# A change to a kernel

A Trainium2 kernel in raw Bass. Each change is traced through the code before it is run; then its result is given, and at the end why.

## The inputs

The reference program's inputs, by name, type and shape:

~~~text
x: float32 [32, 64, 256]
ctx_2048: float32 [32, 64, 256]
mask_BxS2_bf1: bool [32, 64]
L0_xattn_ln1_w: float32 [256]
L0_xattn_ln1_b: float32 [256]
L0_xattn_q_w: float32 [256, 256]
L0_xattn_q_b: float32 [256]
L0_xattn_k_w: float32 [256, 256]
L0_xattn_k_b: float32 [256]
L0_xattn_v_w: float32 [256, 256]
L0_xattn_v_b: float32 [256]
L0_xattn_cproj_w: float32 [256, 256]
L0_xattn_cproj_b: float32 [256]
L0_xattn_ln2_w: float32 [256]
L0_xattn_ln2_b: float32 [256]
L0_xattn_fc_w: float32 [256, 1024]
L0_xattn_fc_b: float32 [1024]
L0_xattn_proj_w: float32 [1024, 256]
L0_xattn_proj_b: float32 [256]
~~~

## The kernel

This version passes the check below. Parts that the changes do not touch are left out, as marked.

~~~python
from contextlib import ExitStack
import numpy as np
import concourse.bass as bass
from concourse import mybir
F32 = mybir.dt.float32
F32R = mybir.dt.float32r
BF16 = mybir.dt.bfloat16
U8 = mybir.dt.uint8
ALU = mybir.AluOpType
ACT = mybir.ActivationFunctionType
AX = mybir.AxisListType
P = 128
B, S, D, H = 32, 64, 256, 16
HD = D // H
INNER = 4 * D
N = B * S
KC = D // P
MB = INNER // P
GT = 256
TT = GT // P
G = N // GT
# ... lines 22 to 25 left out
MASKED = -(2.0 ** 100)
PARTS = 3
Q_SLOTS = (0, 0, 0, 1, 1, 2)
K_SLOTS = (0, 1, 2, 0, 1, 0)
MASK_ROW = HD * len(Q_SLOTS)
# ... lines 31 to 37 stand in the diff
def head_pos(h):
    return (h % 8) * 2 + h // 8
class Group:
    def __init__(self, j, c):
        self.j, self.c = j, c
        self.slot = c % 2
    def count(self, per_group, k=0):
        const = per_group * self.c + k
        if isinstance(self.j, int):
            return 2 * per_group * self.j + const
        return self.j * (2 * per_group) + const
    def loads(self, per_load, before=0):
        const = per_load * (self.c // 2 + 1 - before)
        if isinstance(self.j, int):
            return per_load * self.j + const
        return self.j * per_load + const
    def start(self):
        return self.count(GT)
def wait(eng, sem, value):
    if isinstance(value, int) and value <= 0:
        return
    eng.wait_ge(sem, value)
def build(nc, x, ctx_t, mask, cols, cproj_b, proj_b, q_w, k_w, v_w, cproj_w, fc_w, proj_w, out):
# ... lines 61 to 63 left out
    out_rows = out.rearrange("(t p) d -> p t d", p=P)
    with ExitStack() as stack:
# ... lines 66 to 72 left out
        w_raw = {n: sb(f"w_raw_{n}", [P, KC, D]) for n in names}
        w_hi = {n: sb(f"w_hi_{n}", [P, KC, D], F32R) for n in names}
        w_lo = {n: sb(f"w_lo_{n}", [P, KC, D], F32R) for n in names}
        fc_raw = sb("fc_raw", [P, KC, INNER])
        fc_hi = sb("fc_hi", [P, KC, INNER], F32R)
        fc_lo = sb("fc_lo", [P, KC, INNER], F32R)
        proj_raw = sb("proj_raw", [P, MB, D])
        proj_hi = sb("proj_hi", [P, MB, D], F32R)
        proj_lo = sb("proj_lo", [P, MB, D], F32R)
        col = sb("col", [P, N_COLS])
        q_bias = sb("q_bias", [P, KC])
        fc_bias = sb("fc_bias", [P, MB])
# ... lines 85 to 124 left out
        hb = [sb(f"hb{s}", [P, TT, D]) for s in range(2)]
# ... lines 126 to 140 left out
        bank5 = psum("bank5", [P, 2, 256])
# ... lines 142 to 144 left out
        w_loaded = {n: sem(f"w_loaded_{n}") for n in ("q", "k", "v", "c", "fc", "proj")}
# ... lines 146 to 150 left out
        q_stacked = [sem(f"q_stacked{s}") for s in range(2)]
        k_stacked = [sem(f"k_stacked{s}") for s in range(2)]
        stored = [sem(f"stored{s}") for s in range(2)]
# ... lines 154 to 158 left out
        stacks_set = [sem(f"stacks_set{s}") for s in range(2)]
# ... lines 160 to 162 left out
        w_high = sem("w_high")
        w_split = sem("w_split")
        bias_summed = sem("bias_summed")
        bias_ready = sem("bias_ready")
# ... lines 167 to 172 left out
        shifted = sem("shifted")
# ... lines 174 to 177 left out
        mlp_made = sem("mlp_made")
        k_lead = sem("k_lead")
        k_second = sem("k_second")
        q_lead = sem("q_lead")
        q_second = sem("q_second")
# ... lines 183 to 203 left out
        k_left = sem("k_left")
        q_left = sem("q_left")
# ... lines 206 to 212 left out
        y_made = sem("y_made")
        ctx_high = sem("ctx_high")
        ctx_split = sem("ctx_split")
        rs1_made = sem("rs1_made")
        rs2_made = sem("rs2_made")
        xb_made = sem("xb_made")
        hb_made = sem("hb_made")
        k_third = sem("k_third")
        q_third = sem("q_third")
        o_split = sem("o_split")
        block = stack.enter_context(nc.Block())
        def set_stack(eng, s, stacks, word):
            eng.memset(stacks[s][MASK_ROW:P, :, :].rearrange("p h t -> p (h t)").bitcast(F32), word) \
               .then_inc(stacks_set[s], 1)
        def first_full(c):
            return c.c == 0 and isinstance(c.j, int)
        def late(g):
            return isinstance(g.j, int) and g.count(1) >= G - 2
        def fc_bank(g, m):
            return (bank5, bank6)[m % 2] if late(g) else (bank4, bank5)[m % 2]
        def mlp_out(g, t):
# ... lines 234 to 253 stand in the diff
                for k in range(PARTS):
                    sp.wait_ge(made[k], g.count(1, 1))
                    for n in range(len(slots)):
                        if slots[n] == k:
                            sp.dma_start(stacks[g.slot][HD * n:HD * (n + 1), :, :]
                                         .rearrange("r (h m) t -> r h (m t)", m=KC),
                                         part[name, k][:].rearrange("p m t -> p (m t)")) \
                              .then_inc(stacked[g.slot], 16)
            def stack_mask(g):
                sp.dma_start(k_stack[g.slot][MASK_ROW:MASK_ROW + 1, :, :],
                             mask_row[0:1, bass.ds(g.start(), GT)].unsqueeze(1).broadcast_to([1, H, GT])) \
                  .then_inc(k_stacked[g.slot], 16)
            def stack_k(g):
                stack_up(g, "k", K_SLOTS, k_stack, k_stacked, (k_lead, k_second, k_third))
            def stack_q(g):
                stack_up(g, "q", Q_SLOTS, q_stack, q_stacked, (q_lead, q_second, q_third))
            def first_step(a):
                stack_k(a)
                sp.wait_ge(stacks_set[0], 1)
# ... lines 273 to 296 stand in the diff
                sp.dma_start(x_in[g.slot][:], x_rows[:, bass.ds(g.count(TT), TT), :]).then_inc(x_loaded[g.slot], 16)
            def load_ctx(g):
                wait(sp, ctx_split, g.count(1, -1))
                sp.dma_start(ctx_in[g.slot][:],
                             ctx_v[:, :, bass.ds(g.start(), GT)]).then_inc(ctx_loaded[g.slot], 16)
            def load_w(name, dst, w):
                sp.dma_start(dst[:], w.rearrange("(k p) n -> p k n", p=P)).then_inc(w_loaded[name], 16)
            load_ctx(Group(0, 0))
            load_w("k", w_raw["k"], k_w)
            load_x(Group(0, 0))
            load_w("v", w_raw["v"], v_w)
            sp.dma_start(col[:], cols[:, :]).then_inc(col_loaded, 16)
            load_w("q", w_raw["q"], q_w)
            sp.dma_start(mask_u8[:], mask.rearrange("(a n) -> a n", a=1)).then_inc(mask_loaded, 16)
            load_w("c", w_raw["c"], cproj_w)
            sp.dma_start(cb_rows[:], cproj_b.rearrange("(a n) -> a n", a=1).broadcast_to([P, D])).then_inc(rows_loaded, 16)
            load_w("fc", fc_raw, fc_w)
            sp.dma_start(pb_rows[:], proj_b.rearrange("(a n) -> a n", a=1).broadcast_to([P, D])).then_inc(rows_loaded, 16)
            load_ctx(Group(0, 1))
# ... lines 316 to 332 stand in the diff
        def _(pool):
            gp = nc.gpsimd
            gp.memset(ident[:], 0.0).then_inc(idents_zeroed, 1)
            gp.memset(ident_b[:], 0.0).then_inc(idents_zeroed, 1)
            gp.memset(power[:], -0.5)
# ... lines 338 to 348 left out
            def rest_of_ctx(a):
                pool.wait_ge(ctx_loaded[a.slot], a.loads(16))
                wait(pool, v_made, a.count(1))
                pool.wait_ge(ctx_high, a.count(1, 1))
                gp.tensor_tensor(ctx_lo[:], ctx_in[a.slot][:], ctx_hi[:].bitcast(F32),
                                 ALU.subtract).then_inc(ctx_split, 1)
            def scale_1(a):
                pool.wait_ge(var1_made, a.count(1, 1))
                wait(pool, z_made, a.count(1))
                gp.tensor_tensor(rs1[:], ve1[:], power[:], ALU.pow).then_inc(rs1_made, 1)
            def x_and_bias(a):
                pool.wait_ge(x_loaded[a.slot], a.loads(16))
                wait(pool, hid_made, a.count(2, -2))
# ... lines 362 to 410 stand in the diff
                if not (isinstance(g.j, int) and g.c == 0):
                    wait(pool, stacked[before.slot], before.loads(per_load))
                gp.tensor_tensor(part[n, 2][:], rest[n][:], part[n, 1][:], ALU.subtract).then_inc(made, 1)
            def row_scale(g, p):
                pool.wait_ge(var2_made, g.count(2, p + 1))
                gp.tensor_tensor(rs2[:, p:p + 1], ve2[:, p:p + 1], power[:, 0:1], ALU.pow).then_inc(rs2_made, 1)
            def keep_hidden(g, p):
                pool.wait_ge(hid_made, g.count(2, p + 1))
                if p == 0:
                    wait(pool, y_made, g.count(1, -1))
                gp.tensor_tensor(hb[g.slot][:, p, :], hid[:, p, :], pb_rows[:], ALU.add).then_inc(hb_made, 1)
            def rest_of_o(g, p):
# ... lines 423 to 429 stand in the diff
            def fetch_table(func):
                sc.activation(table_scratch[:], power[0:1, 0:1], func)
            def lead(g, n, made, bank, bias, stacked, per_load, first):
                act.wait_ge(made, g.count(1, 1))
                before = Group(g.j, g.c - 1)
                if not (isinstance(g.j, int) and g.c == 0):
                    wait(act, stacked[before.slot], before.loads(per_load))
                for m in range(KC):
                    last = sc.activation(part[n, 0][:, m, :], bank[:, m, :], ACT.Identity, bias=bias[:, m:m + 1])
                last.then_inc(first, 1)
            def second(g, n, left, made):
                act.wait_ge(left, g.count(1, 1))
                sc.copy(part[n, 1][:], rest[n][:]).then_inc(made, 1)
            def keep_maxima(g, p):
                act.wait_ge(n_turned, g.count(2, p + 1))
                wait(act, shifted, g.count(4, 2 * p))
                sc.copy(n_t[:], n_t_ps).then_inc(n_kept, 1)
            def exp(g, p):
                wait(act, weighed, g.count(2, p - 1))
                for s in range(2):
                    act.wait_ge(shifted, g.count(4, 2 * p + s + 1))
                    sc.activation(probs[p][:, 4 * s:4 * s + 4, :, :],
                                  scores[:, s, :].rearrange("p (h b q) -> p h b q", h=4, b=2),
                                  ACT.Exp, scale=SCALE).then_inc(exped, 1)
            def o_lead(g, p):
                act.wait_ge(o_made, g.count(2, p + 1))
                wait(act, projected, g.count(2, p))
                sc.copy(o_hi[:], o[:]).then_inc(o_high, 1)
            def chunk(g, m):
                act.wait_ge(fc_made, g.count(4, m + 1))
                for h in range(2):
                    last = sc.activation(gelu[:, 2 * m + h, :], fc_bank(g, m)[:, h, :], ACT.Gelu_apprx_tanh,
                                         bias=fc_bias[:, 2 * m + h:2 * m + h + 1])
                last.then_inc(gelued, 1)
            def high(dst, src, count):
                sc.copy(dst[:], src[:]).then_inc(count, 1)
            def high_of_ctx(a):
                act.wait_ge(ctx_loaded[a.slot], a.loads(16))
                wait(act, v_made, a.count(1))
                high(ctx_hi, ctx_in[a.slot], ctx_high)
            def high_of_z2(c):
                act.wait_ge(z2_turned, c.count(1, 1))
                wait(act, fc_made, c.count(4))
                high(z2_hi, bank0, z2_high)
            def keep_even_v(a, zeroed=False):
# ... lines 475 to 477 left out
                wait(act, weighed, a.count(2, -2))
                for par in range(2):
                    last = sc.copy(
                        v_bd[a.slot][S * par:S * par + S, :, :, par, :]
# ... lines 482 to 484 left out
            def high_of_z(a):
                act.wait_ge(z_turned, a.count(1, 1))
                wait(act, q_made, a.count(1))
                high(z_hi, bank1, z_high)
            def lead_k(a):
# ... lines 490 to 495 stand in the diff
                high_of_ctx(a)
                act.wait_ge(w_loaded["q"], 16)
                act.wait_ge(col_loaded, 16)
                for k in range(KC):
                    w1 = col[:, COLS["ln1_w"] + k:COLS["ln1_w"] + k + 1]
                    last = sc.activation(w_hi["q"][:, k, :], w_raw["q"][:, k, :], ACT.Copy, scale=w1)
                last.then_inc(w_high, 1)
                act.wait_ge(w_loaded["v"], 16)
# ... lines 504 to 575 stand in the diff
            def rest_of_w(name, count):
                dve.wait_ge(w_high, count)
                ve.tensor_tensor(w_lo[name][:], w_raw[name][:], w_hi[name][:].bitcast(F32),
                                 ALU.subtract).then_inc(w_split, 1)
            def carry_wait():
                ve.memset(wait_carrier[:], 0.0)
            def maxima(g, p):
                dve.wait_ge(scored, g.count(2, p + 1))
                ve.reduce_max(mx[:], scores[:, :, :].rearrange("p s (h k) -> p (s h) k", k=S),
                              AX.X).then_inc(maxed, 1)
                dve.wait_ge(maxed, g.count(2, p + 1))
                wait(dve, n_turned, g.count(2, p))
                ve.tensor_scalar(n_parts[:, 0, :], mx[:], -1.0, None, ALU.mult).then_inc(n_lead, 1)
                dve.wait_ge(n_lead, g.count(2, p + 1))
                ve.scalar_tensor_tensor(n_rest[:], mx[:], -1.0, n_parts[:, 0, :],
                                        ALU.mult, ALU.subtract).then_inc(n_left, 1)
                dve.wait_ge(n_left, g.count(2, p + 1))
                ve.tensor_copy(n_parts[:, 1, :], n_rest[:]).then_inc(n_second, 1)
                dve.wait_ge(n_second, g.count(2, p + 1))
                ve.tensor_tensor(n_parts[:, 2, :], n_rest[:], n_parts[:, 1, :], ALU.subtract).then_inc(n_split, 1)
            def hidden(g, p):
# ... lines 597 to 599 left out
                wait(dve, hb_made, g.count(2, p - 1))
                ve.tensor_tensor(hid[:, p, :], bank[:, 0, :], xb[g.slot][:, p, :], ALU.add).then_inc(hid_made, 1)
                dve.wait_ge(hid_made, g.count(2, p + 1))
                ve.bn_stats(st2[:, p, :], hid[:, p, :]).then_inc(st2_made, 1)
            def variance2(g, p):
                dve.wait_ge(st2_made, g.count(2, p + 1))
                carry_wait()
                ve.bn_aggr(mv2[:, p, :], st2[:, p, :]).then_inc(mv2_made, 1)
                dve.wait_ge(mv2_made, g.count(2, p + 1))
                ve.tensor_scalar(ve2[:, p:p + 1], mv2[:, p, 1:2], EPS, None, ALU.add).then_inc(var2_made, 1)
            def normal2(g, p):
                dve.wait_ge(rs2_made, g.count(2, p + 1))
                wait(dve, z2_turned, g.count(1))
                ve.tensor_scalar(z2[:, p, :], hid[:, p, :], mv2[:, p, 0:1], rs2[:, p:p + 1],
                                 ALU.subtract, ALU.mult).then_inc(z2_made, 1)
# ... lines 615 to 621 left out
            def outputs(g, p):
# ... lines 623 to 627 left out
            def output(c):
                dve.wait_ge(mlp_made, c.count(1, 1))
                dve.wait_ge(hb_made, c.count(2, 2))
                wait(dve, stored[c.slot], c.loads(16, before=1))
                ve.tensor_tensor(y[c.slot][:], (bank4 if late(c) else bank6)[:], hb[c.slot][:], ALU.add).then_inc(y_made, 1)
            def parts_of(g, m):
# ... lines 634 to 639 left out
            def stats1(a):
                dve.wait_ge(x_loaded[a.slot], a.loads(16))
                for t in range(TT):
                    last = ve.bn_stats(st1[:, t, :], x_in[a.slot][:, t, :])
                last.then_inc(st1_made, 1)
            def variance1(a):
# ... lines 646 to 652 left out
            def normal1(a):
# ... lines 654 to 659 left out
            def left_k(a):
                left(a, "k", k_lead, bank0, col[:, COLS["k_b"]:COLS["k_b"] + KC], k_third, k_left)
            def left_q(a):
                left(a, "q", q_lead, bank1, q_bias, q_third, q_left)
            def keep_odd_v(a):
# ... lines 665 to 672 left out
            def rest_of_z(a):
                dve.wait_ge(z_high, a.count(1, 1))
                wait(dve, q_made, a.count(1))
                ve.tensor_tensor(z_lo[:], bank1[:], z_hi[:].bitcast(F32), ALU.subtract).then_inc(z_split, 1)
            def rest_of_ctx(a):
                dve.wait_ge(ctx_high, a.count(1, 1))
                wait(dve, v_made, a.count(1))
                ve.tensor_tensor(ctx_lo[:], ctx_in[a.slot][:], ctx_hi[:].bitcast(F32),
                                 ALU.subtract).then_inc(ctx_split, 1)
            def rest_of_z2(c):
                dve.wait_ge(z2_high, c.count(1, 1))
                wait(dve, fc_made, c.count(4))
                ve.tensor_tensor(z2_lo[:], bank0[:], z2_hi[:].bitcast(F32), ALU.subtract).then_inc(z2_split, 1)
            def first_step(a):
# ... lines 687 to 693 left out
                ve.memset(ones_bd[:], 0.0).then_inc(ones_zeroed, 1)
                dve.wait_ge(ones_zeroed, 1)
                for w in range(2):
                    ve.memset(ones_bd[S * w:S * w + S, w, :], 1.0).then_inc(ones_ready, 1)
                normal1(a)
                dve.wait_ge(w_high, 2)
                for k in range(KC):
                    w1 = col[:, COLS["ln1_w"] + k:COLS["ln1_w"] + k + 1]
                    last = ve.scalar_tensor_tensor(w_lo["q"][:, k, :], w_raw["q"][:, k, :], w1,
                                                   w_hi["q"][:, k, :].bitcast(F32), ALU.mult, ALU.subtract)
                last.then_inc(w_split, 1)
                left_k(a)
                rest_of_z(a)
                rest_of_w("v", 3)
                dve.wait_ge(bias_summed, 1)
                ve.tensor_tensor(q_bias[:], bank7[:, 0, 0, 0:KC], col[:, COLS["q_b"]:COLS["q_b"] + KC],
                                 ALU.add).then_inc(bias_ready, 1)
# ... lines 711 to 804 stand in the diff
            def three_pass(out_ap, a_hi, a_lo, b_hi, b_lo, first, last):
                mm(out_ap, a_hi, b_hi, start=first, stop=False, skip_group_check=True)
                mm(out_ap, a_lo, b_hi, start=False, stop=False, skip_group_check=True)
                return mm(out_ap, a_hi, b_lo, start=False, stop=last, skip_group_check=True)
            def by_feature(bank, name, r_hi, r_lo):
                for m in range(KC):
                    cols_m = slice(P * m, P * m + P)
                    for k in range(KC):
                        last = three_pass(bank[:, m, :], w_hi[name][:, k, cols_m], w_lo[name][:, k, cols_m],
# ... lines 814 to 820 left out
            def score(g, p):
                wait(pe, exped, g.count(4, 2 * p))
# ... lines 823 to 888 left out
            def make_v(a, t):
# ... lines 890 to 900 left out
            def turn_z(a):
                pe.wait_ge(z_made, a.count(1, 1))
                wait(pe, hid_made, a.count(2, -3))
                turn(bank1, z).then_inc(z_turned, 1)
# ... lines 905 to 907 left out
            def make_q(a):
                pe.wait_ge(z_split, a.count(1, 1))
                by_feature(bank1, "q", z_hi, z_lo).then_inc(q_made, 1)
# ... lines 911 to 917 left out
            def first_step(a):
# ... lines 919 to 930 left out
                pe.wait_ge(w_loaded["c"], 16)
# ... lines 932 to 935 left out
                last.then_inc(bias_summed, 1)
            def first_score(g):
                pe.wait_ge(k_stacked[g.slot], g.loads(16 * LOADS_K))
                pe.wait_ge(q_stacked[g.slot], g.loads(16 * LOADS_Q))
# ... lines 940 to 947 left out
            def mlp_chunks(c, chunks):
                for m in chunks:
                    pe.wait_ge(g_split, c.count(4, m + 1))
                    for t in range(TT):
                        last = mlp(c, m, t)
                return last
            def share_of_fc_bias(blocks):
# ... lines 955 to 984 stand in the diff
                project(b, 1, a)
                pe.wait_ge(w_split, 7)
            def full_step(a, b, c):
                turn_maxima(b, 0)
                if not first_full(c):
                    make_k(a)
                shift(b, 0)
                make_v(a, 0)
# ... lines 993 to 997 left out
                pe.wait_ge(k_left, a.count(1, 1))
# ... lines 999 to 1016 left out
                mlp_chunks(c, (2, 3)).then_inc(mlp_made, 1)
            def last_attention(b, c):
# ... lines 1019 to 1026 left out
                shift(b, 1)
                pe.wait_ge(y_made, c.count(1))
                fc_chunk(c, 1)
                weigh(b, 1)
                for m in (2, 3):
# ... lines 1032 to 1040 stand in the diff
                pe.wait_ge(z2_split, c.count(1, 1))
                for m in range(FC_CHUNKS):
                    if m >= 2:
                        pe.wait_ge(gelued, c.count(4, m - 1))
                    fc_chunk(c, m)
                pe.wait_ge(y_made, c.count(1))
                for t in range(TT):
                    for m in range(FC_CHUNKS):
# ... lines 1049 to 1064 stand in the diff
    from concourse.bass_utils import run_bass_kernel_spmd
    def by_partition(name):
        return np.asarray(inputs["L0_xattn_" + name]).reshape(-1, P).T
    def head_minor(w):
        halves = w.reshape(*w.shape[:-1], KC, P // HD, HD)
# ... lines 1070 to 1089 left out
~~~

## The check

Each version is built for the chip and then run in the instruction-level simulator with its race detector on. The run must end, and the outputs must be finite and agree with the reference within bounds. A version can fail by a data race, a semaphore race, a deadlock, NaN or inf, wrong values, a read of memory that it has not written, or a refusal by the build. The simulator fills memory that was never written with NaN and refuses most reads of bytes that still belong to an earlier tile. The race detector takes semaphore waits and drains, with what follows from them, as order. Queue order serves between TensorE's matmuls and transposes, except in the row-tile case below; on another engine it does not order a compute instruction's write after an earlier compute instruction's read, whatever the distance. It also counts as data races, when nothing orders them, two engines on one PSUM bank and 32-partition quadrant, reads included; two matmuls from different row tiles of one tiling mode into one bank and quadrant; and two Pool instructions in which different Q7 cores both read or both write the same 16 partitions, the cores being counted from each operand's start partition. A wait on an engine's compute instruction covers its earlier compute instructions. Most reads of SBUF or PSUM bytes last written under another tensor's name are refused, padding included.

## Change 1, to the kernel above

~~~diff
--- before.py
+++ after.py
@@ -31,7 +31,6 @@
 LOADS_Q = len(Q_SLOTS)
 LOADS_K = len(K_SLOTS) + 1
 FC_CHUNKS = MB // 2
-LOOPED = False
 PAIR_OF_ONES = float(np.array([0x3F803F80], np.uint32).view(np.float32)[0])
 COLS = {"ln1_w": 0, "ln1_b": 2, "q_b": 4, "k_b": 6, "v_b": 8, "ln2_w": 10, "ln2_b": 12, "fc_b": 14}
 N_COLS = 14 + MB
@@ -234,20 +233,17 @@
             if late(g) and g.count(1) == G - 1 and t:
                 return bank7[:, 0, :, :].rearrange("p k t -> p (k t)")
             return (bank4 if late(g) else bank6)[:, t, :]
-        def run_steps(eng, first_step, step, first=3, last=G - 2):
+        def run_steps(eng, first_step, second_step, full_step, last_attention, last_mlp):
+            looped_from = 3
             first_step(Group(0, 0))
-            step(Group(0, 1), Group(0, 0), None)
-            for i in range(1, first):
-                step(Group(0, i + 1), Group(0, i), Group(0, i - 1))
-            if LOOPED:
-                with eng.Fori(0, (last - first + 1) // 2) as j:
-                    for c in range(2):
-                        step(Group(j, c + first + 1), Group(j, c + first), Group(j, c + first - 1))
-            else:
-                for i in range(first, last + 1):
-                    step(Group(0, i + 1), Group(0, i), Group(0, i - 1))
-            for i in range(last + 1, G + 1):
-                step(Group(0, i + 1) if i + 1 < G else None, Group(0, i) if i < G else None, Group(0, i - 1))
+            second_step(Group(0, 1), Group(0, 0))
+            for i in range(1, looped_from):
+                full_step(Group(0, i + 1), Group(0, i), Group(0, i - 1))
+            with eng.Fori(0, (G - 1 - looped_from) // 2) as j:
+                for i in range(looped_from, looped_from + 2):
+                    full_step(Group(j, i + 1), Group(j, i), Group(j, i - 1))
+            last_attention(Group(0, G - 1), Group(0, G - 2))
+            last_mlp(Group(0, G - 1))
         @block.sync
         def _(sp):
             def stack_up(g, name, slots, stacks, stacked, made):
@@ -273,24 +269,25 @@
                 sp.wait_ge(mask_ready, 1)
                 stack_mask(a)
                 stack_q(a)
-            def step(a, b, c, ahead=True):
-                if a is not None:
-                    if c is None:
-                        sp.wait_ge(stacks_set[1], 2)
-                    wait(sp, shifted, a.count(4, -4))
-                    stack_mask(a)
-                    stack_k(a)
-                    if ahead:
-                        load_x(Group(a.j, a.c + 1))
-                        load_ctx(Group(a.j, a.c + 1))
-                    stack_q(a)
-                if c is not None and b is not None:
-                    sp.wait_ge(y_made, c.count(1, 1))
-                    sp.dma_start(out_rows[:, bass.ds(c.count(TT), TT), :], y[c.slot][:]).then_inc(stored[c.slot], 16)
-                if b is None:
-                    for t in range(TT):
-                        sp.wait_ge(y_made, c.count(1, 1 + t))
-                        sp.dma_start(out_rows[:, c.count(TT, t), :], y[c.slot][:, t, :]).then_inc(stored[c.slot], 16)
+            def second_step(a, b):
+                stack_k(a)
+                sp.wait_ge(stacks_set[1], 1)
+                stack_mask(a)
+                load_x(Group(0, 2))
+                load_ctx(Group(0, 2))
+                stack_q(a)
+            def store(c):
+                sp.wait_ge(y_made, c.count(1, 1))
+                sp.dma_start(out_rows[:, bass.ds(c.count(TT), TT), :], y[c.slot][:]).then_inc(stored[c.slot], 16)
+            def full_step(a, b, c, ahead=True):
+                sp.wait_ge(shifted, a.count(4, -4))
+                stack_mask(a)
+                stack_k(a)
+                if ahead:
+                    load_x(Group(a.j, a.c + 1))
+                    load_ctx(Group(a.j, a.c + 1))
+                stack_q(a)
+                store(c)
             def load_x(g):
                 wait(sp, z_made, g.count(1, -1))
                 wait(sp, xb_made, g.count(1, -1))
@@ -316,17 +313,17 @@
             load_x(Group(0, 1))
             load_w("proj", proj_raw, proj_w)
             first_step(Group(0, 0))
-            step(Group(0, 1), Group(0, 0), None)
-            if LOOPED:
-                with sp.Fori(0, (G - 4) // 2) as j:
-                    for c in range(2):
-                        step(Group(j, c + 2), Group(j, c + 1), Group(j, c))
-            else:
-                for i in range(1, G - 3):
-                    step(Group(0, i + 1), Group(0, i), Group(0, i - 1))
-            for i in range(G - 3, G + 1):
-                step(Group(0, i + 1) if i + 1 < G else None, Group(0, i) if i < G else None, Group(0, i - 1),
-                     ahead=i + 2 < G)
+            second_step(Group(0, 1), Group(0, 0))
+            with sp.Fori(0, (G - 4) // 2) as j:
+                for c in range(2):
+                    full_step(Group(j, c + 2), Group(j, c + 1), Group(j, c))
+            full_step(Group(0, G - 2), Group(0, G - 3), Group(0, G - 4))
+            full_step(Group(0, G - 1), Group(0, G - 2), Group(0, G - 3), ahead=False)
+            store(Group(0, G - 2))
+            last = Group(0, G - 1)
+            for t in range(TT):
+                sp.wait_ge(y_made, last.count(1, 1 + t))
+                sp.dma_start(out_rows[:, last.count(TT, t), :], y[last.slot][:, t, :]).then_inc(stored[last.slot], 16)
             sp.wait_ge(stored[0], 16 * (G // 2))
             sp.wait_ge(stored[1], 16 * (G // 2 - 1 + TT))
         @block.gpsimd
@@ -362,49 +359,59 @@
                 gp.tensor_tensor(xb[a.slot][:], x_in[a.slot][:],
                                  c_bias[:].unsqueeze(1).broadcast_to([P, TT, D]), ALU.add).then_inc(xb_made, 1)
             def set_stacks(s, before):
-                pool.wait_ge(before, 1 + s)
+                pool.wait_ge(before, 1)
                 set_stack(gp, s, k_stack, 0.0)
                 set_stack(gp, s, q_stack, PAIR_OF_ONES)
                 pool.wait_ge(stacks_set[s], 2)
+            def third_k(a):
+                third(a, "k", k_second, k_stacked, 16 * LOADS_K, k_third)
+            def third_q(a):
+                third(a, "q", q_second, q_stacked, 16 * LOADS_Q, q_third)
             def first_step(a):
                 set_select()
                 pool.wait_ge(idents_ready, 2)
                 scale_1(a)
                 set_stacks(0, rs1_made)
-                third(a, "k", k_second, k_stacked, 16 * LOADS_K, k_third)
+                third_k(a)
                 gp.memset(v_bd[0][:], 0.0).then_inc(v_zeroed, 1)
+                scale_1(Group(0, 1))
                 gp.memset(v_bd[1][:], 0.0).then_inc(v_zeroed, 1)
-                third(a, "q", q_second, q_stacked, 16 * LOADS_Q, q_third)
-            def step(a, b, c):
-                if a is not None:
-                    if c is not None and not first_full(c):
-                        rest_of_ctx(a)
-                    scale_1(a)
-                if c is None:
-                    set_stacks(1, rs1_made)
-                    pool.wait_ge(bias_ready, 2)
-                    x_and_bias(b)
-                if c is not None:
-                    if b is not None:
-                        row_scale(c, 0)
-                        row_scale(c, 1)
-                    keep_hidden(c, 0)
-                    keep_hidden(c, 1)
-                if a is not None:
-                    third(a, "k", k_second, k_stacked, 16 * LOADS_K, k_third)
-                    x_and_bias(a)
-                if b is not None and c is not None:
-                    rest_of_o(b, 0)
-                if a is not None:
-                    third(a, "q", q_second, q_stacked, 16 * LOADS_Q, q_third)
-                if b is not None:
-                    if c is None:
-                        rest_of_o(b, 0)
-                        rest_of_ctx(Group(0, 2))
-                    rest_of_o(b, 1)
-                if b is not None and a is None:
-                    row_scale(b, 0)
-                    row_scale(b, 1)
+                third_q(a)
+                set_stacks(1, q_third)
+            def second_step(a, b):
+                third_k(a)
+                pool.wait_ge(bias_ready, 2)
+                x_and_bias(b)
+                third_q(a)
+                x_and_bias(a)
+                rest_of_o(b, 0)
+                rest_of_ctx(Group(0, 2))
+                rest_of_o(b, 1)
+            def full_step(a, b, c):
+                if not first_full(c):
+                    rest_of_ctx(a)
+                scale_1(a)
+                row_scale(c, 0)
+                row_scale(c, 1)
+                keep_hidden(c, 0)
+                keep_hidden(c, 1)
+                third_k(a)
+                x_and_bias(a)
+                rest_of_o(b, 0)
+                third_q(a)
+                rest_of_o(b, 1)
+            def last_attention(b, c):
+                row_scale(c, 0)
+                row_scale(c, 1)
+                keep_hidden(c, 0)
+                keep_hidden(c, 1)
+                rest_of_o(b, 0)
+                rest_of_o(b, 1)
+                row_scale(b, 0)
+                row_scale(b, 1)
+            def last_mlp(c):
+                keep_hidden(c, 0)
+                keep_hidden(c, 1)
             def third(g, n, second, stacked, per_load, made):
                 pool.wait_ge(second, g.count(1, 1))
                 before = Group(g.j, g.c - 1)
@@ -423,7 +430,7 @@
                 pool.wait_ge(o_high, g.count(2, p + 1))
                 wait(pool, projected, g.count(2, p))
                 gp.tensor_tensor(o_lo[:], o[:], o_hi[:].bitcast(F32), ALU.subtract).then_inc(o_split, 1)
-            run_steps(pool, first_step, step)
+            run_steps(pool, first_step, second_step, full_step, last_attention, last_mlp)
         @block.scalar
         def _(act):
             sc = nc.scalar
@@ -490,6 +497,10 @@
                 lead(a, "k", k_made, bank0, col[:, COLS["k_b"]:COLS["k_b"] + KC], k_stacked, 16 * LOADS_K, k_lead)
             def lead_q(a):
                 lead(a, "q", q_made, bank1, q_bias, q_stacked, 16 * LOADS_Q, q_lead)
+            def second_k(a):
+                second(a, "k", k_left, k_second)
+            def second_q(a):
+                second(a, "q", q_left, q_second)
             def first_step(a):
                 act.wait_ge(w_loaded["k"], 16)
                 high(w_hi["k"], w_raw["k"], w_high)
@@ -504,72 +515,79 @@
                 high(w_hi["v"], w_raw["v"], w_high)
                 lead_k(a)
                 high_of_z(a)
-                second(a, "k", k_left, k_second)
+                second_k(a)
                 act.wait_ge(bias_ready, 1)
                 lead_q(a)
                 high_of_ctx(Group(0, 1))
-                second(a, "q", q_left, q_second)
+                second_q(a)
                 keep_even_v(a, zeroed=True)
+            def second_step(a, b):
+                lead_k(a)
+                high_of_z(a)
+                second_k(a)
+                act.wait_ge(w_loaded["c"], 16)
+                high(w_hi["c"], w_raw["c"], w_high)
+                act.wait_ge(w_loaded["fc"], 16)
+                for k in range(KC):
+                    w2 = col[:, COLS["ln2_w"] + k:COLS["ln2_w"] + k + 1]
+                    sc.activation(fc_hi[:, k, :], fc_raw[:, k, :], ACT.Copy, scale=w2).then_inc(w_high, 1)
+                lead_q(a)
+                second_q(a)
+                act.wait_ge(w_loaded["proj"], 16)
+                high(proj_hi, proj_raw, w_high)
                 act.wait_ge(idents_ready, 2)
-            def step(a, b, c):
-                if a is not None and c is not None and not first_full(c):
+                fetch_table(ACT.Exp)
+                keep_maxima(b, 0)
+                exp(b, 0)
+                keep_even_v(a, zeroed=True)
+                keep_maxima(b, 1)
+                exp(b, 1)
+                o_lead(b, 0)
+                high_of_ctx(Group(0, 2))
+                o_lead(b, 1)
+            def full_step(a, b, c):
+                if not first_full(c):
                     high_of_ctx(a)
-                if b is not None:
-                    fetch_table(ACT.Exp)
-                if c is None:
-                    act.wait_ge(w_loaded["c"], 16)
-                    high(w_hi["c"], w_raw["c"], w_high)
-                    act.wait_ge(w_loaded["fc"], 16)
-                    for k in range(KC):
-                        w2 = col[:, COLS["ln2_w"] + k:COLS["ln2_w"] + k + 1]
-                        sc.activation(fc_hi[:, k, :], fc_raw[:, k, :], ACT.Copy, scale=w2).then_inc(w_high, 1)
-                    lead_k(a)
-                    act.wait_ge(w_loaded["proj"], 16)
-                    high(proj_hi, proj_raw, w_high)
-                if b is not None:
-                    keep_maxima(b, 0)
-                if a is not None and c is not None:
-                    lead_k(a)
-                if b is not None:
-                    exp(b, 0)
-                if a is not None:
-                    high_of_z(a)
-                    second(a, "k", k_left, k_second)
-                if a is None:
-                    high_of_z2(c)
-                if b is not None:
-                    keep_maxima(b, 1)
-                if c is None:
-                    lead_q(a)
-                    second(a, "q", q_left, q_second)
-                elif a is not None:
-                    high_of_z2(c)
-                if b is not None:
-                    exp(b, 1)
-                if c is not None:
-                    fetch_table(ACT.Gelu_apprx_tanh)
-                if a is not None:
-                    keep_even_v(a, zeroed=c is None)
-                if a is not None and c is not None:
-                    lead_q(a)
-                if c is not None:
-                    if first_full(c):
-                        act.wait_ge(bias_ready, 3)
-                    chunk(c, 0)
-                if a is not None and c is not None:
-                    second(a, "q", q_left, q_second)
-                if b is not None:
-                    o_lead(b, 0)
-                if c is not None:
-                    chunk(c, 1)
-                    chunk(c, 2)
-                if c is None:
-                    high_of_ctx(Group(0, 2))
-                if b is not None:
-                    o_lead(b, 1)
-                if c is not None:
-                    chunk(c, 3)
-            run_steps(act, first_step, step)
+                fetch_table(ACT.Exp)
+                keep_maxima(b, 0)
+                lead_k(a)
+                exp(b, 0)
+                high_of_z(a)
+                second_k(a)
+                keep_maxima(b, 1)
+                high_of_z2(c)
+                exp(b, 1)
+                fetch_table(ACT.Gelu_apprx_tanh)
+                keep_even_v(a)
+                lead_q(a)
+                if first_full(c):
+                    act.wait_ge(bias_ready, 3)
+                chunk(c, 0)
+                second_q(a)
+                o_lead(b, 0)
+                chunk(c, 1)
+                chunk(c, 2)
+                o_lead(b, 1)
+                chunk(c, 3)
+            def last_attention(b, c):
+                fetch_table(ACT.Exp)
+                keep_maxima(b, 0)
+                exp(b, 0)
+                high_of_z2(c)
+                keep_maxima(b, 1)
+                exp(b, 1)
+                fetch_table(ACT.Gelu_apprx_tanh)
+                chunk(c, 0)
+                o_lead(b, 0)
+                chunk(c, 1)
+                chunk(c, 2)
+                o_lead(b, 1)
+                chunk(c, 3)
+            def last_mlp(c):
+                high_of_z2(c)
+                for m in range(FC_CHUNKS):
+                    chunk(c, m)
+            run_steps(act, first_step, second_step, full_step, last_attention, last_mlp)
         @block.vector
         def _(dve):
             ve = nc.vector
@@ -711,94 +729,94 @@
                 dve.wait_ge(mask_loaded, 16)
                 ve.tensor_scalar(mask_row[:], mask_u8[:], 1.0, -MASKED, ALU.subtract,
                                  ALU.mult).then_inc(mask_ready, 1)
+                stats1(Group(0, 1))
+                variance1(Group(0, 1))
                 left_q(a)
                 rest_of_ctx(Group(0, 1))
+                normal1(Group(0, 1))
                 dve.wait_ge(v_zeroed, 2)
                 keep_odd_v(a)
                 dve.wait_ge(bias_summed, 2)
                 dve.wait_ge(rows_loaded, 32)
                 ve.tensor_tensor(c_bias[:], bank5[:, 0, :], cb_rows[:], ALU.add).then_inc(bias_ready, 1)
-            def step(a, b, c):
-                if a is not None:
-                    stats1(a)
-                if a is not None:
-                    variance1(a)
-                if c is None:
-                    rest_of_w("c", 4)
-                    for k in range(KC):
-                        w2 = col[:, COLS["ln2_w"] + k:COLS["ln2_w"] + k + 1]
-                        dve.wait_ge(w_high, 5 + k)
-                        ve.scalar_tensor_tensor(fc_lo[:, k, :], fc_raw[:, k, :], w2, fc_hi[:, k, :].bitcast(F32),
-                                                ALU.mult, ALU.subtract).then_inc(w_split, 1)
-                    maxima(b, 0)
-                if c is not None and b is not None:
-                    hidden(c, 1)
-                if a is not None:
-                    normal1(a)
-                if c is not None and b is not None:
-                    variance2(c, 1)
-                if a is not None:
-                    left_k(a)
-                if c is not None and b is not None:
-                    normal2(c, 0)
-                    normal2(c, 1)
-                if a is None:
-                    rest_of_z2(c)
-                if b is None:
-                    output(Group(0, c.c - 1))
-                if c is None:
-                    rest_of_z(a)
-                if b is not None:
-                    maxima(b, 1)
-                if a is not None and c is not None:
-                    rest_of_z(a)
-                if c is None:
-                    left_q(a)
-                if b is not None:
-                    outputs(b, 0)
-                if c is not None and a is not None:
-                    rest_of_z2(c)
-                if a is not None:
-                    keep_odd_v(a)
-                if c is None:
-                    dve.wait_ge(bias_summed, 3)
-                    ve.tensor_tensor(fc_bias[:], bank5[:, 1, 0:MB], col[:, COLS["fc_b"]:COLS["fc_b"] + MB],
-                                     ALU.add).then_inc(bias_ready, 1)
-                    dve.wait_ge(w_high, 7)
-                    ve.tensor_tensor(proj_lo[:], proj_raw[:], proj_hi[:].bitcast(F32),
-                                     ALU.subtract).then_inc(w_split, 1)
-                elif a is not None:
-                    left_q(a)
-                if b is not None and a is None:
-                    outputs(b, 1)
-                if c is not None:
-                    parts_of(c, 0)
-                    parts_of(c, 1)
-                if a is not None:
-                    outputs(b, 1)
-                if c is not None:
-                    parts_of(c, 2)
-                    parts_of(c, 3)
-                if b is not None:
-                    hidden(b, 0)
-                    variance2(b, 0)
-                if a is not None:
-                    maxima(a, 0)
-                if b is not None and a is None:
-                    hidden(b, 1)
-                    variance2(b, 1)
-                    normal2(b, 0)
-                    normal2(b, 1)
-                if c is not None and a is not None:
-                    output(c)
-                if b is None:
-                    dve.wait_ge(stored[c.slot], c.loads(16, before=1))
-                    for t in range(TT):
-                        dve.wait_ge(mlp_made, c.count(1, 1 + t))
-                        dve.wait_ge(hb_made, c.count(2, 1 + t))
-                        ve.tensor_tensor(y[c.slot][:, t, :], mlp_out(c, t), hb[c.slot][:, t, :],
-                                         ALU.add).then_inc(y_made, 1)
-            run_steps(dve, first_step, step)
+            def second_step(a, b):
+                left_k(a)
+                rest_of_z(a)
+                rest_of_w("c", 4)
+                for k in range(KC):
+                    w2 = col[:, COLS["ln2_w"] + k:COLS["ln2_w"] + k + 1]
+                    dve.wait_ge(w_high, 5 + k)
+                    ve.scalar_tensor_tensor(fc_lo[:, k, :], fc_raw[:, k, :], w2, fc_hi[:, k, :].bitcast(F32),
+                                            ALU.mult, ALU.subtract).then_inc(w_split, 1)
+                left_q(a)
+                maxima(b, 0)
+                dve.wait_ge(w_high, 7)
+                ve.tensor_tensor(proj_lo[:], proj_raw[:], proj_hi[:].bitcast(F32), ALU.subtract).then_inc(w_split, 1)
+                keep_odd_v(a)
+                maxima(b, 1)
+                outputs(b, 0)
+                dve.wait_ge(bias_summed, 3)
+                ve.tensor_tensor(fc_bias[:], bank5[:, 1, 0:MB], col[:, COLS["fc_b"]:COLS["fc_b"] + MB],
+                                 ALU.add).then_inc(bias_ready, 1)
+                outputs(b, 1)
+                hidden(b, 0)
+                variance2(b, 0)
+                maxima(a, 0)
+            def full_step(a, b, c):
+                stats1(a)
+                variance1(a)
+                hidden(c, 1)
+                normal1(a)
+                variance2(c, 1)
+                left_k(a)
+                normal2(c, 0)
+                normal2(c, 1)
+                maxima(b, 1)
+                rest_of_z(a)
+                outputs(b, 0)
+                rest_of_z2(c)
+                keep_odd_v(a)
+                left_q(a)
+                parts_of(c, 0)
+                parts_of(c, 1)
+                outputs(b, 1)
+                parts_of(c, 2)
+                parts_of(c, 3)
+                hidden(b, 0)
+                variance2(b, 0)
+                maxima(a, 0)
+                output(c)
+            def last_attention(b, c):
+                hidden(c, 1)
+                variance2(c, 1)
+                normal2(c, 0)
+                normal2(c, 1)
+                rest_of_z2(c)
+                maxima(b, 1)
+                outputs(b, 0)
+                outputs(b, 1)
+                parts_of(c, 0)
+                parts_of(c, 1)
+                hidden(b, 0)
+                variance2(b, 0)
+                parts_of(c, 2)
+                hidden(b, 1)
+                variance2(b, 1)
+                normal2(b, 0)
+                normal2(b, 1)
+                parts_of(c, 3)
+            def last_mlp(c):
+                rest_of_z2(c)
+                output(Group(0, c.c - 1))
+                for m in range(FC_CHUNKS):
+                    parts_of(c, m)
+                dve.wait_ge(stored[c.slot], c.loads(16, before=1))
+                for t in range(TT):
+                    dve.wait_ge(mlp_made, c.count(1, 1 + t))
+                    dve.wait_ge(hb_made, c.count(2, 1 + t))
+                    ve.tensor_tensor(y[c.slot][:, t, :], mlp_out(c, t), hb[c.slot][:, t, :],
+                                     ALU.add).then_inc(y_made, 1)
+            run_steps(dve, first_step, second_step, full_step, last_attention, last_mlp)
         @block.tensor
         def _(pe):
             mm = nc.tensor.matmul
@@ -955,30 +973,31 @@
                 return column_sums(bank5[:, 1, 0:MB], fc_raw, "ln2_b", blocks)
             def second_step(a, b):
                 make_k(a)
+                turn_z(a)
                 pe.wait_ge(w_loaded["fc"], 16)
                 pe.wait_ge(bias_ready, 2)
                 share_of_fc_bias(range(0, MB // 2))
+                make_q(a)
                 pe.wait_ge(stacks_set[0], 2)
                 first_score(b)
                 make_v(a, 0)
                 share_of_fc_bias(range(MB // 2, 3 * MB // 4))
                 turn_maxima(b, 0)
-                make_v(a, 1)
                 pe.wait_ge(select_set, 1 + PARTS)
                 shift(b, 0)
-                turn_z(a)
+                make_v(a, 1)
                 score(b, 1)
                 pe.wait_ge(v_even_kept, 1)
                 pe.wait_ge(v_odd_kept, 1)
                 pe.wait_ge(ones_ready, 2)
                 weigh(b, 0)
                 turn_maxima(b, 1)
-                make_q(a)
                 shift(b, 1)
                 share_of_fc_bias(range(3 * MB // 4, MB)).then_inc(bias_summed, 1)
                 weigh(b, 1)
                 pe.wait_ge(w_split, 4)
                 project(b, 0, a)
+                pe.wait_ge(stacks_set[1], 2)
                 first_score(a)
                 make_k(Group(0, 2))
                 pe.wait_ge(bias_ready, 3)
@@ -1032,9 +1051,10 @@
                     pe.wait_ge(gelued, c.count(4, m - 1))
                     fc_chunk(c, m)
                 project(b, 0, None)
+                mlp_chunks(c, (0,))
                 pe.wait_ge(gelued, c.count(4, 3))
                 project(b, 1, None)
-                mlp_chunks(c, (0, 1, 2))
+                mlp_chunks(c, (1, 2))
                 turn_z2(b)
                 mlp_chunks(c, (3,)).then_inc(mlp_made, 1)
             def last_mlp(c):
@@ -1049,16 +1069,7 @@
                         pe.wait_ge(g_split, c.count(4, m + 1))
                         last = mlp(c, m, t)
                     last.then_inc(mlp_made, 1)
-            def step(a, b, c):
-                if c is None:
-                    second_step(a, b)
-                elif a is not None:
-                    full_step(a, b, c)
-                elif b is not None:
-                    last_attention(b, c)
-                else:
-                    last_mlp(c)
-            run_steps(pe, first_step, step)
+            run_steps(pe, first_step, second_step, full_step, last_attention, last_mlp)
 _INS = ("x", "ctx_t", "mask", "cols", "cproj_b", "proj_b", "q_w", "k_w", "v_w", "cproj_w", "fc_w", "proj_w")
 def kernel(**inputs):
     import concourse.bacc as bacc
~~~

### Trace

1. Hunks in order.
- `LOOPED` goes.
- `run_steps` takes five functions, and the middle steps always run in `eng.Fori`.
- SP: `second_step`, `store` and `full_step`. The second step issues `stack_k(1)` before waiting for `stacks_set[1]`, and at 1 instead of 2. SP gets its own `Fori`.
- Pool: `set_stacks` waits for 1; `scale_1(1)` and `set_stacks(1, q_third)` move into the first step; second, full and last steps are written out.
- ACT: the second step is reordered (`high_of_z`, `lead_q`, `keep_even_v` earlier), and `idents_ready` is waited for later.
- DVE: `stats1/variance1/normal1` of group 1 move into the first step; the second step and `last_attention` are reordered.
- PE: `turn_z(1)` and `make_q(1)` move earlier, `make_v(1,1)` goes after `shift(0,0)`, a wait on `stacks_set[1]` is added, and chunk 0 of the last attention's MLP precedes `project(b,1)`.

2. Loop arithmetic. G = 2048/256 = 8. `run_steps`: i = 1, 2 straight, then `Fori(0, 2)` with i = 3, 4. `count` adds 2 per j, so j=0 gives (a,b,c) = (4,3,2), (5,4,3) and j=1 gives (6,5,4), (7,6,5). Then come last_attention(7,6) and last_mlp(7). No group is skipped or repeated. Slots keep their parity under +2j. `loads` for Group(1,4) is 16·(2+1)+16·1 = 64, which is the fourth load of slot 0 (groups 0, 2, 4, 6); this agrees.

3. SP loop. `Fori(0,(8-4)//2)` gives a = 2,3 then 4,5, with stores of 0,1,2,3. Two straight calls take a = 6,7 and store 4,5, then `store(6)` and halves of 7. Loads ahead: a=2 loads 3, a=6 loads 7, a=7 none. Final waits: `stored[0]` 4·16 = 64, and `stored[1]` (3+2)·16 = 80. Both are reached exactly.

4. Does a type test go wrong with a register j? `late` is false for any looped group; MLP groups in the loop reach only 5, and late starts at 6. Groups 6 and 7 reach the MLP in `last_attention` and `last_mlp` with integer j. `first_full` is true only for Group(0,0), in the straight step i=1. The clause `isinstance(g.j, int) and g.c == 0` skips only group 0. Where hidden `hidden` and `project` bodies choose banks is left out.

5. Does `stack_k(1)` collide with the memsets of `k_stack[1]`? It writes rows 0..95; `set_stack` writes rows from MASK_ROW = 96. Row 96 is shared only with `stack_mask`, behind `sp.wait_ge(stacks_set[1], 1)`. The k memset is the first of two Pool increments, as with slot 0, so value 1 means k is set. The q memset is not needed by SP (`stack_q` writes rows 0..95), but PE reads all rows. Before `first_score(a)` stands `pe.wait_ge(stacks_set[1], 2)`, so that read is ordered.

6. Pool cores. The memset starts at partition 96, so cores 0 and 1 write what cores 6 and 7 write in full-height instructions; the Trainium skill's GPSIMD Engine Reference warns that consecutive Pool instructions are no barrier between cores. `set_stacks(1, q_third)` waits for q_third ≥ 1, the increment of `third_q(0)` directly before, which covers the earlier `v_bd` memsets. After it, `pool.wait_ge(stacks_set[s], 2)` holds back `third_k(1)`. For slot 0, rs1_made ≥ 1 comes from `scale_1(0)` directly before. Closed on both sides.

7. Group 1's statistics in the first step. `stats1(1)` writes st1; group 0's `bn_aggr` was followed by the scale that `normal1(0)` used. mv1 is read by `normal1(0)`: z_made, `turn_z(0)`, `high_of_z(0)`, then DVE's `rest_of_z(0)` waits for z_high, all before `variance1(1)`. Pool `scale_1(1)` waits for var1_made ≥ 2 and z_made ≥ 1, so rs1 is free. It follows `third_k(0)`, which depends only on k_second ≥ 1. `normal1(1)` thus gets rs1_made = 2. x_in[1] was loaded before SP's first step. The inside of `normal1` is left out; its turn wait of 1 can be met by `turn_z(0)`.

8. Bank 1 under the earlier `turn_z(1)`. Old q(0) is read by `lead_q(0)` and `left_q(0)`. `turn_z(1)` waits for z_made ≥ 2, whose increment `normal1(1)` stands after `left_q(0)` in DVE order, and `left_q` follows q_lead. `make_q(1)` then waits for z_split ≥ 2, which follows z_high ≥ 2, so both readers of the transpose are finished.

9. Cycle check of the second step.
- PE: make_k(1), turn_z(1), bias_ready ≥ 2 (end of DVE's first step), make_q(1) needing z_split 2.
- ACT: lead_k(1) needs k_made 2 and k_stacked[0] ≥ 112, satisfied by SP's first step; high_of_z(1); second_k(1) needs left_k(1).
- DVE: left_k(1), rest_of_z(1), w_high 4, 5, 6, all issued by ACT before `lead_q(1)`; left_q(1) needs q_lead 2; maxima(0,0) needs first_score(0), issued after make_q(1).
- DVE then waits for w_high 7; ACT reaches it after second_q(1), which needs only left_q(1).
- `keep_odd_v(1)` needs make_v(1,1), after `shift(0,0)`; that needs `keep_maxima(0,0)` on ACT, which needs `turn_maxima(0,0)`, before `shift(0,0)` on PE, and through it the finished `maxima(0,0)`. `exp(0,0)` precedes `keep_even_v(1)`, so `score(0,1)` gets exped 2. No cycle.

10. Rest of that step. Pool: third_k(1), x_and_bias(0) gives xb_made 1, which releases SP's `load_x(2)`, then `stack_q(1)` once third_q(1) is done. `rest_of_ctx(2)` waits for ctx_high 3; ACT issues it after `o_lead(0,0)`, which depends on outputs(0,0), and Pool's `rest_of_o(0,0)` comes first. PE's project waits w_split ≥ 4, matching order c as fourth, and 7 for proj. `fetch_table` reads `power` behind idents_ready ≥ 2, still directly before it.

11. PSUM readers beside `make_v(1,1)`. `shift(0,0)` waits for the kept maxima in its hidden body; the make_v that used to run between turning and shifting now comes later, so no new overlap with ACT's read of `n_t_ps` appears. Where v lies is left out.

12. Full steps, compared call by call with the old branches for a, b, c present: ACT, DVE, Pool and SP sequences agree. `scale_1(1)` occurs once, groups 2..7 each once in `full_step`.

13. Last attention (b=7, c=6). `mlp_chunks(6,(0,))` waits g_split ≥ 25, made by `parts_of(c,0)`, which DVE runs after `outputs(7,1)`. That needs weigh(7,1) and the finished o of p=0, both before this point on PE and not behind chunk 0. Output goes to bank4 through `late`; the fc chunks are in banks 5 and 6. Even if attention results lay in bank4, DVE order puts their read before g_split 25.

14. Then gelued ≥ 27: ACT runs `o_lead(7,0)`, chunks 1 and 2 without needing project(7,1). `o_lead(7,1)` needs projected 15, already issued. DVE `hidden(7,0)` needs projected 15 and hb_made 13; `hidden(7,1)` needs projected 16, issued before chunks 1 and 2 on PE; `parts_of(c,2)` comes before it, so g_split 27 is met. `normal2(7,·)` needs z2_turned 7 and Pool's row scales; `turn_z2(7)` precedes chunk 3, and `parts_of(c,3)` follows without needing it. No cycle.

15. Weighing. The riskiest new access is `turn_z(1)` into bank1 over q(0), closed by `pe.wait_ge(z_made, a.count(1, 1))` with `normal1(1)` after `left_q(a)`. Next is the q_stack mask region of slot 1, closed by `pe.wait_ge(stacks_set[1], 2)`. What stays open is the hidden bodies under a register j and hidden bank choices. No printed line leads to a failure, so the forecast is a pass.

Verdict before the run: it passes the check (chance of passing: 83 in 100).

### Result

The version passed the check.

## Why change 1 passed

A near version deadlocked:

~~~text
DeadlockException: Deadlock detected!
simulate(): machine quiescent with 13 timeline(s) still parked — deadlock:
  Core 0: SP waits for ACT, ACT waits for SP.
  The program has branches, so an instruction said to be still to come may never run.
  Core 0: SP is stuck at I-136 (DMACopy, kernel.py:254): k_lead (Sem145) is 2 and must be >= 3. ACT I-611 (Activation, kernel.py:445) would add 1, but comes 7 instructions after I-602, where ACT is stuck; 2 more instructions would add to it.
[cut]
~~~

From that version to this one:

~~~diff
--- before.py
+++ after.py
@@ -235,12 +235,12 @@
             return (bank4 if late(g) else bank6)[:, t, :]
         def run_steps(eng, first_step, second_step, full_step, last_attention, last_mlp):
+            looped_from = 3
             first_step(Group(0, 0))
             second_step(Group(0, 1), Group(0, 0))
-            for i in range(2, 2 + (G - 3) % 2):
+            for i in range(1, looped_from):
                 full_step(Group(0, i + 1), Group(0, i), Group(0, i - 1))
-            start = 2 + (G - 3) % 2
-            with eng.Fori(0, (G - 1 - start) // 2) as j:
-                for c in range(2):
-                    full_step(Group(j, start + c + 1), Group(j, start + c), Group(j, start + c - 1))
+            with eng.Fori(0, (G - 1 - looped_from) // 2) as j:
+                for i in range(looped_from, looped_from + 2):
+                    full_step(Group(j, i + 1), Group(j, i), Group(j, i - 1))
             last_attention(Group(0, G - 1), Group(0, G - 2))
             last_mlp(Group(0, G - 1))
~~~

It could most easily have broken where the driver hands each group to the engines. With G = 8, `for i in range(1, looped_from)` runs i = 1 and 2, and `Fori` of 2 trips runs i = 3, 4 and then 5, 6. So `full_step` gets a = 2 to 7 once each, as SP's own loop and two straight calls do.

The near version began with `for i in range(2, 2 + (G - 3) % 2)`, which is i = 2 alone, with start 3. ACT, like every engine using `run_steps`, skipped `full_step(Group(0, 2), Group(0, 1), Group(0, 0))`. SP did not skip it: for a = 2 its `stack_k` waits for k_lead ≥ 3, and the message shows 2. ACT went straight to a = 3. The message does not name its wait at I-602; likely it is `high_of_ctx(a)`, whose group 3 load SP issues only after `stack_k` of group 2. The missing increment, I-611, comes 7 instructions later, hence "SP waits for ACT, ACT waits for SP".

The rule comes from the code: the semaphore counts are absolute per group, so every engine must run every group in order. The reordered early steps also hold, by waits such as `pe.wait_ge(stacks_set[1], 2)`. The simulator pass does not test a chip.

The trace in hindsight. The forecast was right. Step 2 decided it, with step 3 for SP: i = 1, 2 straight plus two trips of two give a = 2 to 7 on both sides, and the final counts 64 and 80 recount correctly. Steps 4, 7, 8, 9, 11, 13 and 14 lean partly on left-out bodies (`normal1`, `left`, `make_v`, `shift`, `hidden`, `project`), and step 11 admits that the place of v is unseen. The pass settles, for the simulator, the doubts left open in step 15: the hidden bodies under a register j and the hidden bank choices.

To carry over. When a shared step driver is rewritten with a straight prefix and a loop, list the group indices each engine receives, including an engine that keeps its own loop, and check that no group is missing before trusting semaphore counts computed from the group number.
